# A change to a kernel

A Trainium2 kernel in raw Bass. Each change is traced through the code before it is run; then its result is given, and at the end why.

## The inputs

From the reference program:

~~~python
kernel_name = 'mk_gnn_resnorm_d4_gnn_r8_bff6a4'
~~~

The reference program's inputs, by name, type and shape:

~~~text
x: float32 [6250, 128]
src: int32 [106250]
dst: int32 [106250]
edge_weight1: float32 [106250, 1]
L0_gnn_W1: float32 [128, 128]
L0_gnn_b1: float32 [128]
L0_gnn_W2: float32 [128, 128]
L0_gnn_b2: float32 [128]
L0_gnn_W3: float32 [128, 128]
L0_gnn_b3: float32 [128]
L0_gnn_W4: float32 [128, 128]
L0_gnn_b4: float32 [128]
L1_gnn_W: float32 [256, 128]
L1_gnn_b: float32 [128]
L2_gnn_W: float32 [128, 384]
L2_gnn_b: float32 [128]
L3_gnn_theta_w: float32 [128, 128]
L3_gnn_phi_w: float32 [128, 128]
L3_gnn_fc1_w: float32 [128, 128]
L3_gnn_bn0_g: float32 [128]
L3_gnn_bn0_b: float32 [128]
L3_gnn_bn1_g: float32 [128]
L3_gnn_bn1_b: float32 [128]
~~~

## The kernel

This version passes the check below. Parts that the changes do not touch are left out, as marked.

~~~python
from contextlib import ExitStack
import concourse.bass as bass
from concourse import mybir
F32 = mybir.dt.float32
BF16 = mybir.dt.bfloat16
I32 = mybir.dt.int32
ALU = mybir.AluOpType
ACT = mybir.ActivationFunctionType
AX = mybir.AxisListType
P = 128
class Count:
    def __init__(self, eng, sem, K=0, i=0):
        self.eng, self.sem, self.K, self.i, self.n = eng, sem, K, i, 0
# ... lines 14 to 17 left out
    def wait(self, n=None):
        self.eng.wait_ge(self.sem, self.i * self.K + (self.n if n is None else n))
# ... lines 20 to 22 left out
    def turn(self, i):
        assert self.n in (0, self.K)
        self.i, self.n = i, 0
def gnn_kernel(nc, x, src, dst, edge_weight1, W1, b1, W2, b2, W3, b3, W4, b4, L1W, L1b, L2W, L2b,
               theta_w, phi_w, fc1_w, bn0_g, bn0_b, bn1_g, bn1_b, out):
    N, D = x.shape
    E = src.shape[0]
    NW = -(-N // P)
    NP = NW * P
    ZROW = NP
    EC = 2 * 8 * (-(-E // (P * 16)))
    EP = E // EC
    ER = E - EP * EC
    assert D == P and EP == P - 1 and 0 < ER < EC
    U = 8
    T = (E + NW * (P - 1)) // P
    T = -(-T // (2 * U)) * 2 * U
    TT = T + 2 * U
    assert EC * P - E <= (TT - T) * P
    TG = TT // P
    EB = -(-E // P)
    EL = E - (EB - 1) * P
    assert TG * P == TT and NW + 1 < T // (2 * U)
    ITERS = T // (2 * U)
    J = ITERS // 2
    assert ITERS % 2 == 1
    SLOTS = T * P
    EPS = 1e-5
    CW = 7
    NCH = NW // CW
    assert NCH * CW == NW
    TAIL = N - (NW - 1) * P
    C = CW * P
    LN = 3 * CW + 1
    KB, LNB = 3 + LN, 3 + 2 * CW
    KC, LNC = 1 + LN, 1 + 2 * CW
# ... lines 59 to 73 left out
    wdram = [nc.dram_tensor(f"window_of_tile_{k}", (P, TG), I32).ap() for k in "ds"]
# ... lines 75 to 77 left out
    with ctx:
# ... lines 79 to 83 left out
        cur = sb("cur", [P, NW, D])
# ... lines 85 to 88 left out
        accf = cur[:, :, :].rearrange("p a b -> p (a b)")
# ... lines 90 to 102 left out
        scratch = sb("scratch", [P, 4, C])
# ... lines 104 to 170 left out
        dsum = sb("dsum", [P, NCH])
# ... lines 172 to 179 left out
        b_ring = oh[:, 0, :, :].rearrange("p u c -> p (u c)")[:, 0:C]
# ... lines 181 to 191 left out
        rkq = [sem("rkq_d"), sem("rkq_s")]
        fl_v, fl_p = sem("flag_dve"), sem("flag_pe")
        ld_next, pairs_ok = sem("ld_next"), sem("pairs_ok")
        wc_ok, wc_st, wt_ld = [[sem(f"{n}_{k}") for k in "ds"] for n in ("wcol", "wcol_stored", "wtile_ld")]
# ... lines 196 to 198 left out
        sc_done = [[sem(f"sc_done_{k}{h}") for h in range(2)] for k in "ds"]
# ... lines 200 to 204 left out
        oh_ok = {k: [sem(f"{k}_oh{h}") for h in range(2)] for k in names + ["p5", "pc"]}
        mm_ok = {k: [sem(f"{k}_mm{h}") for h in range(2)] for k in names + ["pc"]}
        add_ok = {k: sem(f"{k}_add") for k in names + ["pc"]}
# ... lines 208 to 210 left out
        nv = {k: sem(f"n{k}_dve") for k in "ABCF"}
        na = {k: sem(f"n{k}_act") for k in "ABCDF"}
        npe = {k: sem(f"n{k}_pe") for k in "AB"}
        nst = {k: sem(f"n{k}_store") for k in "ABCE"}
        dn_v, dn_p, dn_a, d_sq = sem("norm_dve"), sem("norm_pe"), sem("norm_act"), sem("norm_squares")
        nv2, na2 = sem("nD2_dve"), sem("nD2_act")
        n_in, n_t, n_cp, n_y, n_m = [sem(f"nCD_{n}") for n in ("in", "turned", "copied", "y", "product")]
        chunks_before = {"C": 0, "D": NCH}
        e_t, e_cp, e_ab, e_s, e_mu = [sem(f"nE_{n}") for n in ("turned", "copied", "product", "split", "mean")]
        z2, p_add, c_ev = sem("acc2_zero"), sem("pc_add2"), sem("pc_evicted")
        wt_pe, wt_dve = sem("wt_pe"), sem("wt_dve")
        q_tr = [sem("p5_tr0"), sem("p5_tr1")]
        q_a = [sem("p5_a0"), sem("p5_a1")]
        q_t = [sem("p5_t0"), sem("p5_t1")]
        q_e = [sem("p5_e0"), sem("p5_e1")]
        q_sq = [sem("p5_sq0"), sem("p5_sq1")]
        q_cp = [sem("p5_cp0"), sem("p5_cp1")]
        q_st = [sem("p5_st0"), sem("p5_st1")]
        bn_v, bn_a, bn_p = sem("bn_dve"), sem("bn_act"), sem("bn_pe")
        b_ld = [[sem(f"b_ld{par}{h}") for h in range(2)] for par in range(2)]
        b_r = [sem("b_r0"), sem("b_r1")]
        b_mm = [sem("b_mm0"), sem("b_mm1")]
# ... lines 233 to 238 stand in the diff
        @block.sync
        def _(sp):
            sp.wait_ge(init_v, IV)
            for k, a in ((0, dst), (1, src)):
                sp.dma_start(key_i[0:EP, k, :], a[0:EP * EC].rearrange("(p c) -> p c", p=EP)).then_inc(ld_edges, 16)
                sp.dma_start(key_i[EP:P, k, 0:ER], a[EP * EC:E].rearrange("(p c) -> p c", p=1)).then_inc(ld_edges, 16)
            sp.dma_start(nxt[0:EP, :], dst[1:EP * EC + 1].rearrange("(p c) -> p c", p=EP)).then_inc(ld_next, 16)
            sp.dma_start(nxt[EP:P, 0:ER - 1], dst[EP * EC + 1:E].rearrange("(p c) -> p c", p=1)).then_inc(ld_next, 16)
            w = edge_weight1.rearrange("e o -> (e o)")
            sp.dma_start(wgt[0:EP, :], w[0:EP * EC].rearrange("(p c) -> p c", p=EP)).then_inc(ld_edges, 16)
            sp.dma_start(wgt[EP:P, 0:ER], w[EP * EC:E].rearrange("(p c) -> p c", p=1)).then_inc(ld_edges, 16)
            sp.dma_start(pairs[EB - 2:EB, :, :].rearrange("q k c -> q (k c)"), gidx[0][0:2, 0:4 * P]).then_inc(pairs_ok, 16)
            sp.wait_ge(pairs_ok, 16)
            for k, a in ((0, src), (2, dst)):
                sp.dma_start(pairs[0:EB - 1, k, :], a[0:E - EL].rearrange("(q c) -> q c", c=P)).then_inc(pairs_ok, 16)
                sp.dma_start(pairs[0:EB - 2, k + 1, :], a[P:E - EL].rearrange("(q c) -> q c", c=P)).then_inc(pairs_ok, 16)
                sp.dma_start(pairs[EB - 1:EB, k, 0:EL], a[E - EL:E].rearrange("(q c) -> q c", q=1)).then_inc(pairs_ok, 16)
                sp.dma_start(pairs[EB - 2:EB - 1, k + 1, 0:EL], a[E - EL:E].rearrange("(q c) -> q c", q=1)).then_inc(pairs_ok, 16)
# ... lines 257 to 278 left out
            def load_records(k):
                for h in range(2):
                    sp.wait_ge(sc_done[k][h], EC // 2 * 16)
                sp.dma_start(rec[k][:, :, :], (rec_dst, rec_src)[k].rearrange("(p t) r -> p t r", p=P)).then_inc(rec_ld[k], 16)
            window_rows(0)
            sp.wait_ge(fl_v, FLV)
            unsorted = sp.value_load(flag[0:1, 0:1], min_val=0, max_val=1)
# ... lines 286 to 299 stand in the diff
            with sp.Fori(0, ITERS) as i:
                for h in range(2):
# ... lines 302 to 309 stand in the diff
                        sp.wait_ge(b_r[h], j * 2 + (par - 1))
                    sp.dma_start(eb[par][:, h, :], e_store[j * 4 + (2 * (par - start) + h), :, :]).then_inc(b_ld[par][h], 16)
            load_e(0, 0, 0)
            load_e(0, 1, 0)
            with sp.Fori(1, J) as j:
# ... lines 315 to 318 left out
            with sp.Fori(J + 1, ITERS) as j:
                load_e(j, 0, ITERS)
                load_e(j, 1, ITERS)
            sp.wait_ge(nv["F"], NCH * KF)
            sp.dma_start(out[0:(NW - 1) * P, :].rearrange("(w p) f -> p w f", p=P), cur[:, 0:NW - 1, :]).then_inc(res_st, 16)
            sp.dma_start(out[(NW - 1) * P:N, :], cur[0:TAIL, NW - 1, :]).then_inc(res_st, 16)
            sp.wait_ge(res_st, 32)
        @block.gpsimd
        def _(pool):
# ... lines 328 to 332 left out
                      allow_small_or_imprecise_dtypes=True).then_inc(init, 1)
            pool.wait_ge(init_v, 5)
            pool.affine_select(out=ident[:, :], in_=ident[:, :], compare_op=ALU.not_equal, fill=1.0,
                               base=0, pattern=[[-1, P]], channel_multiplier=1).then_inc(init, 1)
            pool.affine_select(out=upper[:, :], in_=upper[:, :], compare_op=ALU.is_gt, fill=0.0,
# ... lines 338 to 346 stand in the diff
                        pool.sem_inc(taken, 1)
                        for u in range(U):
# ... lines 349 to 358 stand in the diff
                            pool.indirect_dma_start(
                                msg[:, h, u, 0:D], None, table,
                                bass.IndirectOffsetOnAxis(ap=idxr[:, h, u:u + 1], axis=0)).then_inc(g_got[name][h], 16)
            pool.wait_ge(filled, 32)
            pool.wait_ge(pairs_ok, 16 * 9)
# ... lines 364 to 368 left out
            with pool.Else():
                pool.wait_ge(sh_v, SHQ)
                for j in range(TG):
                    pool.indirect_dma_start(
                        blk[:, j, :, :].rearrange("p k c -> p (k c)"), None, pairs.rearrange("q k c -> q (k c)"),
                        bass.IndirectOffsetOnAxis(ap=blk_i[:, j:j + 1], axis=0)).then_inc(sh_got, 16)
            pool.wait_ge(tbl0, 32)
            gather("p1", mm_ok["p1"], U, ITERS)
            pool.wait_ge(pos_ready[1], 1)
            scatter(1, rec_src, 0, SCI // 2)
            pool.wait_ge(nst["A"], 16 * NCH)
            gather("p2", mm_ok["p2"], U, ITERS)
            scatter(1, rec_src, SCI // 2, SCI)
            pool.wait_ge(nst["B"], 16 * NCH)
# ... lines 383 to 389 stand in the diff
            pool.memset(acc2[:, :, :], 0.0).then_inc(z2, 1)
            pool.wait_ge(z2, 1)
# ... lines 392 to 400 stand in the diff
        @block.scalar
        def _(act):
            def signs_of(k, i, before):
                if before is not None:
                    act.wait_ge(sgn_ok, before)
                w = whalf[:, i:i + 1] if type(i) is int else whalf[:, bass.ds(i, 1)]
                o = sgn[:, k, i:i + 1] if type(i) is int else sgn[:, k, bass.ds(i, 1)]
# ... lines 408 to 411 left out
            with act.Fori(HC + 1, NW + 1) as i:
                signs_of(0, i, i - HC)
            act.wait_ge(rk[1], 2)
            with act.Fori(0, NW + 1) as i:
# ... lines 416 to 420 left out
            def index_ring(name, k, scale=False):
                for h in range(2):
                    act.copy(idxr[:, h, :], gidx[k][:, h * U:(h + 1) * U]).then_inc(g_idx[name], 1)
                with act.Fori(0, ITERS) as i:
                    for h in range(2):
                        act.wait_ge(g_got[name][h], i * (16 * U) + 16 * U)
                        act.copy(idxr[:, h, :], gidx[k][:, bass.ds(i * (2 * U) + (2 + h) * U, U)]).then_inc(g_idx[name], 1)
                        if scale:
                            for u in range(U):
                                act.activation(msg[:, h, u, 0:D], msg[:, h, u, 0:D], ACT.Copy,
                                               scale=rec[k][:, bass.ds(i * (2 * U) + (h * U + u), 1), 2]).then_inc(scaled[h], 1)
            act.wait_ge(unpacked[0], 1)
# ... lines 433 to 441 stand in the diff
                act.wait_ge(nv["A"], i * 2 + 2)
                act.activation(cur[:, bass.ds(i * CW, CW), :], y[:, :, :], ACT.Relu).then_inc(na["A"], 1)
            def ln_sqrt(sem_a, sem_v, i, K, k):
                act.wait_ge(sem_v, i * K + k)
# ... lines 446 to 452 stand in the diff
            index_ring("p3", 1, scale=True)
            def sage(p, last):
                def copy(i):
                    act.wait_ge(n_t, i * 2 + (2 * chunks_before[p] + 2))
                    act.copy(sT[:, :], psflat[:, 0:C]).then_inc(n_cp, 1)
                    act.copy(nT[:, :], psflat[:, 1024:1024 + C]).then_inc(n_cp, 1)
                copy(0)
                with act.Fori(0, NCH - 1) as i:
                    copy(i + 1)
                    last(i)
                last(NCH - 1)
# ... lines 464 to 475 stand in the diff
            act.wait_ge(dn_p, 1)
            act.activation(small[:, 4:5], psflat[:, 0:1], ACT.Sqrt).then_inc(dn_a, 1)
            def copy_x3(i):
                act.wait_ge(e_t, i + 1)
                act.copy(sT[:, :], psflat[:, 0:C]).then_inc(e_cp, 1)
# ... lines 481 to 488 stand in the diff
            ln_sqrt(na2, nv2, 0, KD2, LND2)
            copy_x3(0)
            ln_sqrt(na2, nv2, 1, KD2, LND2)
            with act.Fori(1, NCH - 1) as i:
                split_chunk(i - 1)
                copy_x3(i)
                ln_sqrt(na2, nv2, i + 1, KD2, LND2)
            split_chunk(NCH - 2)
            copy_x3(NCH - 1)
            split_chunk(NCH - 1)
            act.wait_ge(bn_v, 4)
            for h in range(2):
                act.wait_ge(g_got["p4"][h], ITERS * 16 * U)
# ... lines 502 to 512 stand in the diff
                    act.wait_ge(g_got["p5"][h], i * (16 * U) + 16 * U)
                    act.copy(idxr[:, h, :], gidx[0][:, bass.ds(i * (2 * U) + (2 + h) * U, U)]).then_inc(g_idx["p5"], 1)
            act.wait_ge(bn_v, 6)
            act.activation(small[:, 5:6], small[:, 6:7], ACT.Sqrt, bias=epsc[:, :]).then_inc(bn_a, 1)
            act.wait_ge(bn_v, 8)
            act.activation(small[:, 8:9], bn[:, 1:2], ACT.Relu).then_inc(bn_a, 1)
            def relu_e(h, j, par):
                act.wait_ge(b_ld[par][h], j * 16 + 16)
                if type(j) is not int or j + par > 0:
# ... lines 522 to 526 left out
            with act.Fori(1, J) as j:
                for par in range(2):
                    for h in range(2):
                        relu_e(h, j, par)
            for h in range(2):
                relu_e(h, J, 0)
# ... lines 533 to 541 stand in the diff
                for h in range(2):
                    if h == 0:
                        relu_e(1, j, par)
                    elif not last:
# ... lines 546 to 552 stand in the diff
                        c_evict(i - 1)
            relu_e(0, J, 1)
            c_turn(J, 1, first=True)
            with act.Fori(J + 1, ITERS - 1) as j:
                c_turn(j, 0)
                c_turn(j, 1)
            c_turn(ITERS - 1, 0)
            c_turn(ITERS - 1, 1, last=True)
            c_evict(ITERS - 1)
            with act.Fori(0, NCH) as i:
# ... lines 563 to 568 stand in the diff
            pe.matmul(PS[:, 5, 0:1], ones[:, :], small[:, 5:6], start=True, stop=True).then_inc(fl_p, 1)
            def count_sums(k):
                if k == 0:
                    pe.wait_ge(rkl, HC)
                pe.wait_ge(rk[k], CN[k])
# ... lines 574 to 593 left out
                return PS[:, 3 * h + u // 3, (u % 3) * D1:(u % 3 + 1) * D1]
            def segsum(name):
                with pe.Fori(0, ITERS) as i:
                    for h in range(2):
                        pe.wait_ge(oh_ok[name][h], i + 1)
# ... lines 599 to 605 stand in the diff
            def turn_chunk(to, frm):
                for j in range(CW):
                    mm = pe.transpose(psflat[:, to + j * P:to + (j + 1) * P], frm[:, j * P:(j + 1) * P], ident[:, :])
                return mm
            def conv(p, wa, wb, kv, s_step):
# ... lines 611 to 620 stand in the diff
                    mm.then_inc(npe[p], 1)
            def sage(p, ws_x, w_n):
                def turn(i):
                    pe.wait_ge(n_in, i * 2 + (2 * chunks_before[p] + 2))
                    turn_chunk(0, s_ring).then_inc(n_t, 1)
# ... lines 626 to 632 stand in the diff
                            pe.matmul(o, sT[:, j * P:(j + 1) * P], wx, start=(n == 0), stop=False)
                        mm = pe.matmul(o, nT[:, j * P:(j + 1) * P], w_n, start=False, stop=True)
                    mm.then_inc(n_m, 1)
                turn(0)
                with pe.Fori(0, NCH - 1) as i:
                    product(i)
                    turn(i + 1)
                product(NCH - 1)
            segsum("p1")
            conv("A", wA[0], wA[1], 2, 1)
            segsum("p2")
            conv("B", wA[2], wA[3], KB, 1)
            segsum("p3")
            sage("C", [wL1[:, 0, :]], wL1[:, 1, :])
# ... lines 647 to 660 left out
            def e_mean(i, first=False, last=False):
                pe.wait_ge(e_s, i * 3 + 3)
                for j in range(CW):
                    pe.matmul(psflat[:, 3072:3073], s2a[:, j * P:(j + 1) * P], deg_dst[:, bass.ds(i * CW + j, 1)],
                              start=(first and j == 0), stop=False, skip_group_check=True)
                    mm = pe.matmul(psflat[:, 3072:3073], b_ring[:, j * P:(j + 1) * P], deg_src[:, bass.ds(i * CW + j, 1)],
                                   start=False, stop=(last and j == CW - 1), skip_group_check=True)
                mm.then_inc(e_mu, 1)
# ... lines 669 to 673 left out
            with pe.Fori(2, NCH) as i:
                e_turn(i)
                e_mean(i - 1)
                e_product(i)
            e_mean(NCH - 1, last=True)
            pe.wait_ge(bn_v, 3)
            pe.matmul(PS[:, 7, 0:P], ones[:, :], diag[:, :], start=True, stop=True).then_inc(bn_p, 1)
            pe.wait_ge(bn_v, 4)
# ... lines 682 to 708 stand in the diff
            pe.wait_ge(bn_v, BNV + 2)
            pe.transpose(PS[:, 6, 0:P], fcs[:, :], ident[:, :]).then_inc(bn_p, 1)
            pe.transpose(PS[0:3, 6, P:2 * P], small[:, 24:27], ident[:, :]).then_inc(bn_p, 1)
# ... lines 712 to 718 stand in the diff
                    mm = pe.matmul(o, ones3[:, :], shrow[:, :], start=False, stop=True)
                mm.then_inc(b_mm[h], 1)
            def c_turn(i, last=False):
# ... lines 722 to 730 stand in the diff
                    mm.then_inc(mm_ok["pc"][h], 1)
            c_product(0, 0)
            with pe.Fori(0, ITERS - 1) as i:
                c_turn(i)
            c_turn(ITERS - 1, last=True)
        @block.vector
        def _(dve):
# ... lines 738 to 777 left out
            def count(k):
                c = cc[k]
                if k == 0:
                    dve.tensor_scalar(scan[:, 0, :], winf[0][:, :], wnum[:, 0:1], None, ALU.is_equal, ALU.add,
                                      accum_out=cnt[:, 0:1]).then_inc(rkl, 1)
                    with dve.Fori(1, HC) as i:
                        dve.wait_ge(rkl, i)
                        dve.tensor_scalar(scan[:, 0, :], winf[0][:, :], wnum[:, bass.ds(i, 1)], None, ALU.is_equal, ALU.add,
                                          accum_out=cnt[:, bass.ds(i, 1)]).then_inc(rkl, 1)
# ... lines 787 to 799 left out
                c.link(dve.memset(off[:, NW:NW + 1], float(T)))
# ... lines 801 to 807 left out
            def records(k):
                c, r = cc[k], (raw, raw_s)[k]
                lo = mask[:, 0, :]
                c.link(dve.tensor_scalar(lo, key_i[:, k, :], P - 1, None, ALU.bitwise_and))
                c.inc(dve.tensor_copy(r[:, :, 1], lo))
                c.inc(dve.tensor_copy(r[:, :, 0], key_i[:, 1 - k, :]))
# ... lines 814 to 833 stand in the diff
                c.inc(dve.tensor_copy(scan[:, 0, :], lo))
                c.link(dve.tensor_copy(scan[:, 1, :], hi))
                dve.scalar_tensor_tensor(out=pos[:, k, :], in0=scan[:, 0, :], scalar=float(TT), in1=scan[:, 1, :],
                                         op0=ALU.mult, op1=ALU.add).then_inc(pos_ready[k], 1)
                dve.wait_ge(pos_ready[k], 1)
            def long_way():
                records(0)
                with dve.Fori(0, NW + 1) as i:
# ... lines 842 to 883 left out
                dve.wait_ge(filled, 32)
                for k in range(2):
                    c.link(dve.tensor_copy(rec[0][:, :, k].rearrange("l (p j) -> l j p", j=TG),
                                           psflat[:, k * 1024:k * 1024 + TT].rearrange("l (j p) -> l j p", j=TG)))
            def windows(k, h, i):
# ... lines 889 to 903 stand in the diff
                return PS[:, 3 * h + u // 3, (u % 3) * D1:(u % 3 + 1) * D1].rearrange("p (o c) -> p o c", o=1)
            def ahead(name, k, got, width):
                one_hots(name, k, 0, 0, mm_ok[name])
                def turn(i, last=False, rank=False):
                    if rank:
                        place_mask(1, i)
                    for h in range(2):
                        ws = windows(k, h, i)
                        if not (last and h):
                            one_hots(name, k, 1 - h, i + h, mm_ok[name])
                        add_windows(name, h, i, ws, got, width)
                        if rank:
                            (place_scan, place_take)[h](1, i)
                if name == "p1":
                    with dve.Fori(0, NW + 1) as i:
                        turn(i, rank=True)
                with dve.Fori(NW + 1 if name == "p1" else 0, ITERS - 1) as i:
                    turn(i)
                turn(ITERS - 1, last=True)
            z = Count(dve, acc_zero)
            def segsum(name, k):
                if k:
                    dve.wait_ge(rec_ld[k], 16)
# ... lines 927 to 933 stand in the diff
                long_way()
            with dve.Else():
                short_way()
            dve.tensor_copy(gidx[0][:, :], rec[0][:, :, 0]).then_inc(unpacked[0], 1)
            dve.wait_ge(unpacked[0], 1)
# ... lines 939 to 955 left out
            ps3 = psflat[:, 2048:2048 + C].rearrange("p (j c) -> p j c", j=CW)
            def ln(c, i, sem_a, a_val):
                for j in range(CW):
                    c.inc(dve.bn_stats(lnst[:, j, :], y[:, j, :]))
                c.wait()
                dve.sem_inc(vtaken, 1)
                for j in range(CW):
                    c.inc(dve.bn_aggr(lnmv[:, j, :], lnst[:, j, :]))
                dve.wait_ge(sem_a, a_val)
                c.link(dve.reciprocal(lnrs[:, :], lnsd[:, :]))
                for j in range(CW):
                    c.inc(dve.tensor_scalar(cur[:, bass.ds(i * CW + j, 1), :], y[:, j:j + 1, :], lnmv[:, j, 0:1],
                                            lnrs[:, j:j + 1], ALU.subtract, ALU.mult))
                c.wait()
            dve.wait_ge(tbl0, 32)
            segsum("p1", 0)
            place_end(1)
            dv = Count(dve, n_pass["A"])
            dv.link(dve.tensor_copy(deg_dst[:, :], acc[:, :, D]))
# ... lines 975 to 996 stand in the diff
                cc.link(dve.tensor_scalar(rdeg[:, :], deg[:, :], 1.0, None, ALU.max))
                cc.link(dve.reciprocal(rdeg[:, :], rdeg[:, :]))
            def sage(p, out_of):
                def inputs(i):
                    ch = bass.ds(i * CW, CW)
                    dve.wait_ge(n_t, i * 2 + 2 * chunks_before[p])
                    dve.sem_inc(vtaken, 1)
                    dve.tensor_copy(s3, cur[:, ch, :]).then_inc(n_in, 1)
# ... lines 1005 to 1007 left out
                def outputs(i):
                    dve.wait_ge(n_m, i + (chunks_before[p] + 1))
                    out_of(i)
                inputs(0)
                with dve.Fori(0, NCH - 1) as i:
                    inputs(i + 1)
                    outputs(i)
                outputs(NCH - 1)
            segsum("p3", 1)
            dv = Count(dve, n_pass["C"])
            dv.link(dve.tensor_copy(deg_src[:, :], acc[:, :, D]))
            reciprocal_degree(dv, deg_src)
# ... lines 1020 to 1026 stand in the diff
            sage("C", out_c)
            dve.wait_ge(nv["C"], KC * NCH)
            segsum("p4", 0)
# ... lines 1030 to 1042 stand in the diff
            def x3_chunk(i):
                c = Count(dve, nv2, KD2, i)
                ch = bass.ds(i * CW, CW)
                c.link(dve.scalar_tensor_tensor(out=y[:, :, :], in0=x0[:, ch, :], scalar=small[:, 10:11],
                                                in1=cur[:, ch, :], op0=ALU.mult, op1=ALU.add))
                ln(c, i, na2, i + 1)
                dve.wait_ge(e_t, i)
                dve.sem_inc(vtaken, 1)
                c.inc(dve.tensor_copy(s3, cur[:, ch, :]))
                assert c.n == KD2
            x3_chunk(0)
            with dve.Fori(1, NCH) as i:
# ... lines 1055 to 1064 stand in the diff
            c.link(dve.tensor_tensor(x0[:, :, :], x0[:, :, :],
                                     PS[:, 7, 0:P].rearrange("p (o c) -> p o c", o=1).to_broadcast([P, NW, D]),
                                     ALU.subtract))
            with dve.Fori(0, ITERS) as i:
# ... lines 1069 to 1079 stand in the diff
            dve.wait_ge(bn_a, 1)
            c.link(dve.reciprocal(small[:, 12:13], small[:, 5:6]))
            c.link(dve.tensor_tensor(scale0, small[:, 12:13], bn[:, 0:1], ALU.mult))
            dve.wait_ge(bn_p, 2)
            c.link(dve.tensor_copy(small[:, 13:14], PS[:, 7, 0:1]))
            with dve.Fori(0, ITERS) as i:
                for h in range(2):
                    dve.wait_ge(b_mm[h], i + 1)
# ... lines 1088 to 1094 stand in the diff
            c.link(dve.scalar_tensor_tensor(out=small[:, 19:20], in0=small[:, 18:19], scalar=EMPTY / E,
                                            in1=small[:, 16:17], op0=ALU.mult, op1=ALU.add))
            c.link(dve.tensor_tensor(small[:, 18:19], small[:, 13:14], small[:, 19:20], ALU.subtract))
            c.link(dve.tensor_tensor(small[:, 18:19], small[:, 18:19], small[:, 18:19], ALU.mult))
            c.link(dve.tensor_scalar(small[:, 21:22], small[:, 17:18], SLOTS / E, None, ALU.mult))
            c.link(dve.scalar_tensor_tensor(out=small[:, 14:15], in0=small[:, 18:19], scalar=-EMPTY / SLOTS,
# ... lines 1101 to 1114 left out
            t.link(dve.tensor_copy(small[:, 25:26], shcol[:, 1:2]))
            c.link(dve.tensor_tensor(small[:, 26:27], small[:, 27:28], small[:, 25:26], ALU.subtract))
            dve.wait_ge(bn_p, 4)
            c.link(dve.tensor_copy(fcsT[:, :], PS[:, 6, 0:P]))
            c.link(dve.tensor_copy(shrow[:, :], PS[0:3, 6, P:2 * P]))
# ... lines 1120 to 1128 stand in the diff
                if not last:
                    one_hots("pc", 0, 0, i + 1, mm_ok["pc"])
            one_hots("pc", 0, 0, 0, mm_ok["pc"])
# ... lines 1132 to 1139 stand in the diff
                c.link(dve.tensor_tensor(n3, acc[:, ch, 0:D], acc2[:, ch, :], ALU.add))
                c.link(dve.tensor_tensor(n3, n3,
                                         rdeg[:, ch].rearrange("p (j o) -> p j o", o=1).to_broadcast([P, CW, D]), ALU.mult))
                c.link(dve.tensor_tensor(n3, n3, cur[:, ch, :], ALU.add))
                c.link(dve.scalar_tensor_tensor(out=y[:, :, :], in0=n3, scalar=0.0, in1=cur[:, ch, :],
                                                op0=ALU.max, op1=ALU.add))
                ln(c, i, na["F"], i + 1)
# ... lines 1147 to 1166 left out
~~~

## The check

Each version is built for the chip and then run in the instruction-level simulator with its race detector on. The run must end, and the outputs must be finite and agree with the reference within bounds. A version can fail by a data race, a semaphore race, a deadlock, NaN or inf, wrong values, a read of memory that it has not written, or a refusal by the build. The simulator fills memory that was never written with NaN and refuses most reads of bytes that still belong to an earlier tile. The race detector takes semaphore waits and drains, with what follows from them, as order. Queue order serves between TensorE's matmuls and transposes, except in the row-tile case below; on another engine it does not order a compute instruction's write after an earlier compute instruction's read, whatever the distance. It also counts as data races, when nothing orders them, two engines on one PSUM bank and 32-partition quadrant, reads included; two matmuls from different row tiles of one tiling mode into one bank and quadrant; and two Pool instructions in which different Q7 cores both read or both write the same 16 partitions, the cores being counted from each operand's start partition. A wait on an engine's compute instruction covers its earlier compute instructions. Most reads of SBUF or PSUM bytes last written under another tensor's name are refused, padding included.

## Change 1, to the kernel above

~~~diff
--- before.py
+++ after.py
@@ -233,6 +233,11 @@
         b_bn = [sem("b_bn0"), sem("b_bn1")]
         c_y = [sem("c_y0"), sem("c_y1")]
         res_st = sem("res_st")
+        H0 = 1
+        started = [n_y, e_mu, d_sq, p_add, c_ev, nst["E"], na["A"], na["B"], na["D"], npe["A"], npe["B"]]
+        started += rkq + list(add_ok.values())
+        for pair in list(mm_ok.values()) + [q_e, q_st, q_t, q_sq, b_bn, c_y]:
+            started += pair
         scale0, mu0, mfc, sh1 = small[:, 0:1], small[:, 1:2], small[:, 2:3], small[:, 3:4]
         def cols8(i, h):
             return bass.ds(i * (2 * U) + h * U, U)
@@ -286,14 +291,14 @@
             with sp.If(unsorted == 1):
                 load_records(0)
             window_rows(1)
-            def store_chunks(ph_, ready, K, sem_, src_of):
+            def store_chunks(ready, K, before, sem_, src_of):
                 with sp.Fori(0, NCH) as i:
-                    sp.wait_ge(ready, i * K + K)
+                    sp.wait_ge(ready, i * K + (K + before))
                     sp.dma_start(table_w[:, bass.ds(i * CW, CW), :], src_of(i)).then_inc(sem_, 16)
-            store_chunks("A", na["A"], 3, nst["A"], lambda i: cur[:, bass.ds(i * CW, CW), :])
-            store_chunks("B", nv["B"], KB, nst["B"], lambda i: cur[:, bass.ds(i * CW, CW), :])
+            store_chunks(na["A"], 3, H0, nst["A"], lambda i: cur[:, bass.ds(i * CW, CW), :])
+            store_chunks(nv["B"], KB, 0, nst["B"], lambda i: cur[:, bass.ds(i * CW, CW), :])
             load_records(1)
-            store_chunks("C", nv["C"], KC, nst["C"], lambda i: cur[:, bass.ds(i * CW, CW), :])
+            store_chunks(nv["C"], KC, 0, nst["C"], lambda i: cur[:, bass.ds(i * CW, CW), :])
             with sp.Fori(0, NCH) as i:
                 sp.wait_ge(e_s, i * 3 + 3)
                 sp.dma_start(table_w[:, bass.ds(i * CW, CW), :], b_ring.rearrange("p (j c) -> p j c", j=CW)).then_inc(nst["E"], 16)
@@ -302,8 +307,8 @@
                     sp.wait_ge(q_cp[h], i + 1)
                     sp.dma_start(e_store[i * 2 + h, :, :], el[:, h, :]).then_inc(q_st[h], 16)
             for h in range(2):
-                sp.wait_ge(q_st[h], ITERS * 16)
-                sp.wait_ge(q_e[h], ITERS)
+                sp.wait_ge(q_st[h], ITERS * 16 + H0)
+                sp.wait_ge(q_e[h], ITERS + H0)
             def load_e(j, par, start):
                 for h in range(2):
                     if type(j) is not int or j > 0:
@@ -338,9 +343,10 @@
                                base=0, pattern=[[1, P]], channel_multiplier=-1).then_inc(init, 1)
             pool.memset(epsc[:, :], EPS).then_inc(init, 1)
             def scatter(k, r, a, b):
-                with pool.Fori(a, b) as i:
+                def turn(i):
                     for h in range(2):
-                        pool.wait_ge(sc_done[k][h], i * (16 * U))
+                        if type(i) is not int:
+                            pool.wait_ge(sc_done[k][h], i * (16 * U))
                         pool.tensor_copy(posr[:, h, :], pos[:, k, cols8(i, h)]).then_inc(sc_ring[k], 1)
                         pool.tensor_copy(recr[k][:, h, :, 0:2 + k], (raw, raw_s)[k][:, cols8(i, h), 0:2 + k]).then_inc(sc_ring[k], 1)
                         pool.wait_ge(sc_ring[k], i * 4 + (2 * h + 2))
@@ -349,10 +355,14 @@
                             pool.indirect_dma_start(
                                 r, bass.IndirectOffsetOnAxis(ap=posr[:, h, u:u + 1], axis=0),
                                 recr[k][:, h, u, :], None).then_inc(sc_done[k][h], 16)
+                if a == 0:
+                    turn(0)
+                with pool.Fori(max(a, 1), b) as i:
+                    turn(i)
             def gather(name, free, n, iters):
                 with pool.Fori(0, iters) as i:
                     for h in range(2):
-                        pool.wait_ge(free[h], i)
+                        pool.wait_ge(free[h], i + H0)
                         pool.wait_ge(g_idx[name], i * 2 + (h + 1))
                         pool.sem_inc(taken, 1)
                         for u in range(n):
@@ -383,7 +393,7 @@
             gather("p3", mm_ok["p3"], U, ITERS)
             pool.wait_ge(nst["C"], 16 * NCH)
             gather("p4", mm_ok["p4"], U, ITERS)
-            pool.wait_ge(nst["E"], 16 * NCH)
+            pool.wait_ge(nst["E"], 16 * NCH + H0)
             gather("p5", q_e, U, ITERS)
             for h in range(2):
                 pool.wait_ge(q_a[h], ITERS * U)
@@ -392,9 +402,9 @@
             with pool.Fori(0, ITERS) as i:
                 ws = nc.values_load_multi_w_load_instructions(
                     wtile[0][0:1, cols8(i, 1)], engines=[mybir.EngineType.Pool], min_val=0, max_val=NW - 1)[1]
-                pool.wait_ge(c_ev, i + 1)
+                pool.wait_ge(c_ev, i + 1 + H0)
                 for u in range(U):
-                    pool.wait_ge(p_add, i * U + u)
+                    pool.wait_ge(p_add, i * U + u + H0)
                     pool.sem_inc(taken, 1)
                     a = acc2[:, bass.ds(ws[u], 1), :]
                     pool.tensor_tensor(a, a, ev[:, u:u + 1, :], ALU.add).then_inc(p_add, 1)
@@ -433,9 +443,9 @@
             index_ring("p1", 0)
             def conv(p, b, last):
                 with act.Fori(0, NCH) as i:
-                    act.wait_ge(npe[p], i * 3 + 1)
+                    act.wait_ge(npe[p], i * 3 + 1 + H0)
                     act.copy(sT[:, :], psflat[:, 0:C]).then_inc(na[p], 1)
-                    act.wait_ge(npe[p], i * 3 + 2)
+                    act.wait_ge(npe[p], i * 3 + 2 + H0)
                     act.activation(nT[:, :], psflat[:, 1024:1024 + C], ACT.Relu, bias=b[:, :]).then_inc(na[p], 1)
                     last(i)
             def relu_h1(i):
@@ -446,7 +456,7 @@
                 act.activation(lnsd[:, :], lnmv[:, :, 1], ACT.Sqrt, bias=epsc[:, :]).then_inc(sem_a, 1)
             act.wait_ge(ld_w, 16 * 19)
             conv("A", bcol[0], relu_h1)
-            act.wait_ge(na["A"], 3 * NCH)
+            act.wait_ge(na["A"], 3 * NCH + H0)
             index_ring("p2", 0)
             conv("B", bcol[1], lambda i: ln_sqrt(na["B"], nv["B"], i, KB, LNB))
             unpack(1)
@@ -464,12 +474,12 @@
             sage("C", lambda i: ln_sqrt(na["C"], nv["C"], i, KC, LNC))
             index_ring("p4", 0)
             def tanh_d(i):
-                act.wait_ge(n_y, i + (NCH + 1))
+                act.wait_ge(n_y, i + (NCH + 1) + H0)
                 act.activation(x0[:, bass.ds(i * CW, CW), :], y[:, :, :], ACT.Tanh).then_inc(na["D"], 1)
-                act.wait_ge(na["D"], i + 1)
+                act.wait_ge(na["D"], i + 1 + H0)
                 if type(i) is int:
                     act.wait_ge(dn_v, 1)
-                act.wait_ge(d_sq, i)
+                act.wait_ge(d_sq, i + H0)
                 act.activation(oh[:, 0, 0:CW, :], x0[:, bass.ds(i * CW, CW), :], ACT.Square,
                                accum_out=dsum[:, bass.ds(i, 1)]).then_inc(d_sq, 1)
             sage("D", tanh_d)
@@ -481,8 +491,8 @@
             def split_chunk(i):
                 ab = psflat[:, 1024:1024 + 2 * C].rearrange("p (j c) -> p j c", j=CW)
                 act.wait_ge(e_ab, i + 1)
-                act.wait_ge(e_mu, i)
-                act.wait_ge(nst["E"], i * 16)
+                act.wait_ge(e_mu, i + H0)
+                act.wait_ge(nst["E"], i * 16 + H0)
                 act.copy(s2a[:, :].rearrange("p (j c) -> p j c", j=CW), ab[:, :, 0:D]).then_inc(e_s, 1)
                 act.copy(x0[:, bass.ds(i * CW, CW), :], ab[:, :, 0:D]).then_inc(e_s, 1)
                 act.copy(b_ring.rearrange("p (j c) -> p j c", j=CW), ab[:, :, D:2 * D]).then_inc(e_s, 1)
@@ -502,11 +512,11 @@
                 act.copy(idxr[:, h, :], gidx[0][:, h * U:(h + 1) * U]).then_inc(g_idx["p5"], 1)
             with act.Fori(0, ITERS) as i:
                 for h in range(2):
-                    act.wait_ge(q_e[h], i)
+                    act.wait_ge(q_e[h], i + H0)
                     act.wait_ge(q_tr[h], i + 1)
                     act.copy(ohT[:, h, :, :], PS[:, 2 * h:2 * h + 2, :].rearrange("p b (u c) -> p (b u) c", c=P)).then_inc(q_t[h], 1)
-                    act.wait_ge(q_e[h], i + 1)
-                    act.wait_ge(q_st[h], i * 16)
+                    act.wait_ge(q_e[h], i + 1 + H0)
+                    act.wait_ge(q_st[h], i * 16 + H0)
                     e = psflat[:, (4 + 2 * h) * 512:(6 + 2 * h) * 512]
                     act.copy(el[:, h, :], e).then_inc(q_cp[h], 1)
                     act.activation(rT[:, h, :], e, ACT.Square, accum_out=sq[:, bass.ds(i * 2 + h, 1)]).then_inc(q_sq[h], 1)
@@ -533,9 +543,9 @@
             act.wait_ge(bn_v, BNV)
             act.activation(small[:, 15:16], small[:, 14:15], ACT.Sqrt, bias=epsc[:, :]).then_inc(bn_a, 1)
             def c_evict(i):
-                act.wait_ge(mm_ok["pc"][1], i + 1)
+                act.wait_ge(mm_ok["pc"][1], i + 1 + H0)
                 if type(i) is not int or i > 0:
-                    act.wait_ge(p_add, i * U)
+                    act.wait_ge(p_add, i * U + H0)
                 act.copy(ev, PS[:, 6:8, :].rearrange("p b (u c) -> p (b u) c", c=D)).then_inc(c_ev, 1)
             def c_turn(j, par, first=False, last=False):
                 i = j * 2 + (par - ITERS)
@@ -546,7 +556,7 @@
                         relu_e(0, j if par == 0 else j + 1, 1 - par)
                     act.wait_ge(b_mm[h], j * 2 + (par + 1))
                     if not first:
-                        act.wait_ge(mm_ok["pc"][h], i)
+                        act.wait_ge(mm_ok["pc"][h], i + H0)
                     act.activation(msg[:, h, :, 0:D], PS[:, 2 * h:2 * h + 2, :].rearrange("p b (u c) -> p (b u) c", c=D),
                                    ACT.Relu).then_inc(c_y[h], 1)
                     if not h and not first:
@@ -563,6 +573,8 @@
                 ln_sqrt(na["F"], nv["F"], i, KF, LNF)
         @block.tensor
         def _(pe):
+            for s in started:
+                pe.sem_inc(s, H0)
             pe.wait_ge(init, 6)
             pe.wait_ge(init_v, IV)
             pe.wait_ge(fl_v, 2)
@@ -599,7 +611,7 @@
                         pe.wait_ge(g_got[name][h], (i + 1) * (16 * U))
                         if name == "p3":
                             pe.wait_ge(scaled[h], i * U + U)
-                        pe.wait_ge(add_ok[name], i * (2 * U))
+                        pe.wait_ge(add_ok[name], i * (2 * U) + H0)
                         for u in range(U):
                             mm = pe.matmul(slot(h, u), oh[:, h, u, :], msg[:, h, u, :], start=True, stop=True)
                         mm.then_inc(mm_ok[name][h], 1)
@@ -611,10 +623,10 @@
                 with pe.Fori(0, NCH) as i:
                     pe.wait_ge(nv[p], i * kv + s_step)
                     turn_chunk(0, s_ring).then_inc(npe[p], 1)
-                    pe.wait_ge(na[p], i * 3 + 1)
+                    pe.wait_ge(na[p], i * 3 + 1 + H0)
                     pe.matmul(psflat[:, 1024:1536], wa[:, :], sT[:, 0:512], start=True, stop=True)
                     pe.matmul(psflat[:, 1536:1024 + C], wa[:, :], sT[:, 512:C], start=True, stop=True).then_inc(npe[p], 1)
-                    pe.wait_ge(na[p], i * 3 + 2)
+                    pe.wait_ge(na[p], i * 3 + 2 + H0)
                     for j in range(CW):
                         mm = pe.matmul(psflat[:, 2048 + j * P:2048 + (j + 1) * P], nT[:, j * P:(j + 1) * P], wb[:, :],
                                        start=True, stop=True)
@@ -626,7 +638,7 @@
                     turn_chunk(1024, n_ring).then_inc(n_t, 1)
                 def product(i):
                     pe.wait_ge(n_cp, i * 2 + (2 * chunks_before[p] + 2))
-                    pe.wait_ge(n_y, i + chunks_before[p])
+                    pe.wait_ge(n_y, i + chunks_before[p] + H0)
                     for j in range(CW):
                         o = psflat[:, 2048 + j * P:2048 + (j + 1) * P]
                         for n, wx in enumerate(ws_x):
@@ -682,27 +694,27 @@
             with pe.Fori(0, ITERS) as i:
                 for h in range(2):
                     pe.wait_ge(oh_ok["p5"][h], i + 1)
-                    pe.wait_ge(q_t[h], i)
+                    pe.wait_ge(q_t[h], i + H0)
                     for u in range(U):
                         mm = pe.transpose(PS[:, 2 * h + u // 4, (u % 4) * P:(u % 4 + 1) * P], oh[:, h, u, :], ident[:, :])
                     mm.then_inc(q_tr[h], 1)
-                    pe.wait_ge(q_t[h], i + 1)
+                    pe.wait_ge(q_t[h], i + 1 + H0)
                     pe.wait_ge(q_a[h], i * U + U)
                     pe.wait_ge(g_got["p5"][h], (i + 1) * (16 * U))
-                    pe.wait_ge(q_sq[h], i)
+                    pe.wait_ge(q_sq[h], i + H0)
                     for u in range(U):
                         o = PS[:, 4 + 2 * h + u // 4, (u % 4) * P:(u % 4 + 1) * P]
                         pe.matmul(o, abuf[:, h, u, :], ohT[:, h, u, :], start=True, stop=False)
                         mm = pe.matmul(o, msg[:, h, u, 0:D], ident[:, :], start=False, stop=True)
                     mm.then_inc(q_e[h], 1)
             for h in range(2):
-                pe.wait_ge(q_sq[h], ITERS)
+                pe.wait_ge(q_sq[h], ITERS + H0)
             pe.wait_ge(bn_a, 2)
             pe.matmul(PS[:, 7, 0:1], fcT[:, :], small[:, 8:9], start=True, stop=True).then_inc(bn_p, 1)
             with pe.Fori(0, ITERS) as i:
                 for h in range(2):
                     pe.wait_ge(b_r[h], i + 1)
-                    pe.wait_ge(b_bn[h], i * 2)
+                    pe.wait_ge(b_bn[h], i * 2 + H0)
                     for s in range(2):
                         mm = pe.matmul(PS[:, 2 * h + s, :], fcT[:, :], rT[:, h, s * 512:(s + 1) * 512], start=True, stop=True)
                     mm.then_inc(b_mm[h], 1)
@@ -712,7 +724,7 @@
             pe.wait_ge(bn_v, BNV + 4)
             def c_product(h, i):
                 pe.wait_ge(b_r[h], i + (ITERS + 1))
-                pe.wait_ge(c_y[h], i)
+                pe.wait_ge(c_y[h], i + H0)
                 for u in range(U):
                     o = PS[:, 2 * h + u // 4, (u % 4) * P:(u % 4 + 1) * P]
                     pe.matmul(o, rT[:, h, u * P:(u + 1) * P], fcsT[:, :], start=True, stop=False)
@@ -722,9 +734,9 @@
                 for h in range(2):
                     if not (last and h):
                         c_product(1 - h, i + h)
-                    pe.wait_ge(c_y[h], i + 1)
+                    pe.wait_ge(c_y[h], i + 1 + H0)
                     pe.wait_ge(oh_ok["pc"][h], i + 1)
-                    pe.wait_ge(c_ev if h else add_ok["pc"], i if h else i * U)
+                    pe.wait_ge(c_ev if h else add_ok["pc"], (i if h else i * U) + H0)
                     for u in range(U):
                         mm = pe.matmul(PS[:, 4 + 2 * h + u // 4, (u % 4) * P:(u % 4 + 1) * P], oh[:, h, u, :],
                                        msg[:, h, u, 0:D], start=True, stop=True)
@@ -814,20 +826,20 @@
                 c.inc(dve.tensor_copy(r[:, :, 2], wgt[:, :]))
                 c.wait()
             def place_mask(k, i):
-                dve.wait_ge(rkq[k], i * 3)
+                dve.wait_ge(rkq[k], i * 3 + H0)
                 dve.tensor_scalar(mask[:, 0, :], winf[k][:, :], wnum[:, bass.ds(i, 1)], None, ALU.is_equal).then_inc(rkq[k], 1)
             def place_scan(k, i):
-                dve.wait_ge(rkq[k], i * 3 + 1)
+                dve.wait_ge(rkq[k], i * 3 + 1 + H0)
                 dve.tensor_tensor_scan(scan[:, 0, :], mask[:, 0, :], zeros_e[:, :], off[:, bass.ds(i, 1)],
                                        ALU.add, ALU.add).then_inc(rkq[k], 1)
             def place_take(k, i):
-                dve.wait_ge(rkq[k], i * 3 + 2)
+                dve.wait_ge(rkq[k], i * 3 + 2 + H0)
                 dve.sem_inc(vtaken, 1)
                 dve.copy_predicated(posf[:, :], mask[:, 0, :], scan[:, 0, :]).then_inc(rkq[k], 1)
             def place_end(k):
                 c = cc[k]
                 lo, hi = mask[:, 0, :], mask[:, 1, :]
-                dve.wait_ge(rkq[k], 3 * (NW + 1))
+                dve.wait_ge(rkq[k], 3 * (NW + 1) + H0)
                 c.link(dve.tensor_copy(pos[:, k, :], posf[:, :]))
                 c.inc(dve.tensor_scalar(lo, pos[:, k, :], P - 1, None, ALU.bitwise_and))
                 c.link(dve.tensor_scalar(hi, pos[:, k, :], 7, None, ALU.arith_shift_right))
@@ -889,15 +901,15 @@
                 return nc.values_load_multi_w_load_instructions(
                     wtile[k][0:1, cols8(i, h)], engines=[mybir.EngineType.DVE], min_val=0, max_val=NW - 1)[1]
             def one_hots(name, k, h, i, free):
-                dve.wait_ge(free[h], i)
+                dve.wait_ge(free[h], i + H0)
                 dve.tensor_tensor(oh[:, h, :, :],
                                   col[:, :].rearrange("p (o c) -> p o c", o=1).to_broadcast([P, U, P]),
                                   rec[k][:, cols8(i, h), 1:2].to_broadcast([P, U, P]),
                                   ALU.is_equal).then_inc(oh_ok[name][h], 1)
             def add_windows(name, h, i, ws, got, width):
-                dve.wait_ge(mm_ok[name][h], i + 1)
+                dve.wait_ge(mm_ok[name][h], i + 1 + H0)
                 for u in range(U):
-                    dve.wait_ge(add_ok[name], i * (2 * U) + (h * U + u))
+                    dve.wait_ge(add_ok[name], i * (2 * U) + (h * U + u) + H0)
                     a = acc[:, bass.ds(ws[u], 1), 0:width]
                     dve.tensor_tensor(a, a, got(h, u), ALU.add).then_inc(add_ok[name], 1)
             def slot(h, u):
@@ -927,7 +939,7 @@
                 dve.wait_ge(wt_ld[k], 16)
                 z.link(dve.memset(acc[:, :, :], 0.0))
                 ahead(name, k, slot, D1)
-                dve.wait_ge(add_ok[name], T)
+                dve.wait_ge(add_ok[name], T + H0)
             count(0)
             unsorted = dve.value_load(flag[0:1, 0:1], min_val=0, max_val=1)
             with dve.If(unsorted == 1):
@@ -975,22 +987,22 @@
             with dve.Fori(0, NCH) as i:
                 c = Count(dve, nv["A"], 2, i)
                 ch = bass.ds(i * CW, CW)
-                dve.wait_ge(npe["A"], i * 3)
+                dve.wait_ge(npe["A"], i * 3 + H0)
                 c.inc(dve.tensor_tensor(s3, x0[:, ch, :], acc[:, ch, 0:D], ALU.add))
-                dve.wait_ge(npe["A"], i * 3 + 3)
-                dve.wait_ge(na["A"], i * 3)
+                dve.wait_ge(npe["A"], i * 3 + 3 + H0)
+                dve.wait_ge(na["A"], i * 3 + H0)
                 c.inc(dve.tensor_tensor(y[:, :, :], ps3, brc(brow[0]), ALU.add))
-            dve.wait_ge(na["A"], 3 * NCH)
+            dve.wait_ge(na["A"], 3 * NCH + H0)
             segsum("p2", 0)
             with dve.Fori(0, NCH) as i:
                 c = Count(dve, nv["B"], KB, i)
                 ch = bass.ds(i * CW, CW)
-                dve.wait_ge(npe["B"], i * 3)
+                dve.wait_ge(npe["B"], i * 3 + H0)
                 c.inc(dve.tensor_tensor(s3, cur[:, ch, :], acc[:, ch, 0:D], ALU.add))
-                dve.wait_ge(npe["B"], i * 3 + 3)
+                dve.wait_ge(npe["B"], i * 3 + 3 + H0)
                 c.link(dve.tensor_tensor(y[:, :, :], ps3, brc(brow[1]), ALU.add))
                 c.link(dve.tensor_tensor(y[:, :, :], y[:, :, :], x0[:, ch, :], ALU.add))
-                ln(c, i, na["B"], i * 3 + 3)
+                ln(c, i, na["B"], i * 3 + (3 + H0))
                 assert c.n == KB
             dve.wait_ge(nv["B"], KB * NCH)
             def reciprocal_degree(cc, deg):
@@ -1020,7 +1032,7 @@
             def out_c(i):
                 c = Count(dve, nv["C"], KC, i)
                 dve.tensor_tensor(y[:, :, :], ps3, brc(bL1), ALU.add).then_inc(n_y, 1)
-                dve.wait_ge(n_y, i + 1)
+                dve.wait_ge(n_y, i + 1 + H0)
                 c.link(dve.tensor_tensor(y[:, :, :], y[:, :, :], cur[:, bass.ds(i * CW, CW), :], ALU.add))
                 ln(c, i, na["C"], i + 1)
                 assert c.n == KC
@@ -1030,13 +1042,13 @@
             dv = Count(dve, n_pass["D"])
             reciprocal_degree(dv, deg_dst)
             def out_d(i):
-                dve.wait_ge(na["D"], i)
+                dve.wait_ge(na["D"], i + H0)
                 dve.tensor_tensor(y[:, :, :], ps3, brc(bL2), ALU.add).then_inc(n_y, 1)
             sage("D", out_d)
-            dve.wait_ge(na["D"], NCH)
+            dve.wait_ge(na["D"], NCH + H0)
             c = Count(dve, dn_v)
             c.link(dve.tensor_scalar(x0[:, NW - 1, :], x0[:, NW - 1, :], small[:, 20:21], None, ALU.mult))
-            dve.wait_ge(d_sq, NCH)
+            dve.wait_ge(d_sq, NCH + H0)
             c.link(dve.tensor_reduce(small[:, 7:8], dsum[:, :], AX.X, ALU.add))
             dve.wait_ge(dn_a, 1)
             c.link(dve.reciprocal(small[:, 10:11], small[:, 4:5]))
@@ -1055,10 +1067,10 @@
                 x3_chunk(i)
             z.link(dve.memset(acc[:, :, :], 0.0))
             c = Count(dve, bn_v)
-            dve.wait_ge(e_mu, NCH)
+            dve.wait_ge(e_mu, NCH + H0)
             c.link(dve.tensor_copy(mu0, psflat[:, 3072:3073]))
             dve.wait_ge(e_s, 3 * NCH)
-            dve.wait_ge(nst["E"], 16 * NCH)
+            dve.wait_ge(nst["E"], 16 * NCH + H0)
             c.link(dve.tensor_scalar(mfc, mu0, 1.0 / E, None, ALU.mult))
             c.inc(dve.tensor_scalar(diag[:, :], ident[:, :], mfc, None, ALU.mult))
             dve.wait_ge(bn_p, 1)
@@ -1069,11 +1081,11 @@
                 for h in range(2):
                     ws = windows(0, h, i)
                     one_hots("p5", 0, h, i, q_tr)
-                    dve.wait_ge(q_e[h], i)
+                    dve.wait_ge(q_e[h], i + H0)
                     for u in range(U):
                         dve.tensor_copy(abuf[:, h, u:u + 1, :], x0[:, bass.ds(ws[u], 1), :]).then_inc(q_a[h], 1)
             for h in range(2):
-                dve.wait_ge(q_sq[h], ITERS)
+                dve.wait_ge(q_sq[h], ITERS + H0)
             c.link(dve.tensor_reduce(small[:, 11:12], sq[:, :], AX.X, ALU.add))
             c.link(dve.tensor_scalar(small[:, 6:7], small[:, 11:12], 1.0 / E, None, ALU.mult))
             assert c.n == 6
@@ -1088,7 +1100,7 @@
                     for s in range(2):
                         dve.bn_stats(stats[:, bass.ds(i * 4 + (2 * h + s), 1), :], PS[:, 2 * h + s, :]).then_inc(b_bn[h], 1)
             for h in range(2):
-                dve.wait_ge(b_bn[h], 2 * ITERS)
+                dve.wait_ge(b_bn[h], 2 * ITERS + H0)
             c.link(dve.bn_aggr(small[:, 16:18], stats[:, :, :].rearrange("p a b -> p (a b)")))
             EMPTY = SLOTS - E
             c.link(dve.tensor_tensor(small[:, 18:19], small[:, 16:17], small[:, 13:14], ALU.subtract))
@@ -1120,9 +1132,9 @@
             def pc_turn(i, last=False):
                 one_hots("pc", 0, 1, i, mm_ok["pc"])
                 ws = windows(0, 0, i)
-                dve.wait_ge(mm_ok["pc"][0], i + 1)
+                dve.wait_ge(mm_ok["pc"][0], i + 1 + H0)
                 for u in range(U):
-                    dve.wait_ge(add_ok["pc"], i * U + u)
+                    dve.wait_ge(add_ok["pc"], i * U + u + H0)
                     a = acc[:, bass.ds(ws[u], 1), 0:D]
                     g = PS[:, 4 + u // 4, (u % 4) * P:(u % 4 + 1) * P].rearrange("p (o c) -> p o c", o=1)
                     dve.tensor_tensor(a, a, g, ALU.add).then_inc(add_ok["pc"], 1)
@@ -1132,8 +1144,8 @@
             with dve.Fori(0, ITERS - 1) as i:
                 pc_turn(i)
             pc_turn(ITERS - 1, last=True)
-            dve.wait_ge(add_ok["pc"], ITERS * U)
-            dve.wait_ge(p_add, ITERS * U)
+            dve.wait_ge(add_ok["pc"], ITERS * U + H0)
+            dve.wait_ge(p_add, ITERS * U + H0)
             with dve.Fori(0, NCH) as i:
                 c = Count(dve, nv["F"], KF, i)
                 ch = bass.ds(i * CW, CW)
~~~

### Trace

1. Hunks in order.
- Setup: `H0 = 1` and a list `started`. It holds n_y, e_mu, d_sq, p_add, c_ev, nst["E"], na A/B/D, npe A/B, rkq, every add_ok, every mm_ok pair, and the pairs q_e, q_st, q_t, q_sq, b_bn, c_y.
- SP: `store_chunks` takes `before`, which is H0 for na["A"] and 0 for nv["B"] and nv["C"]. The final q_st and q_e waits gain H0.
- Pool: `scatter` peels its first trip and drops the wait there. `gather` waits `free[h] >= i + H0`. The nst["E"], c_ev and p_add waits gain H0.
- Activation: waits on npe, na, n_y, d_sq, e_mu, nst["E"], q_e, q_st, mm_ok["pc"] and p_add gain H0.
- PE: a new first loop, `pe.sem_inc(s, H0)`. Waits on add_ok, na, n_y, q_t, q_sq, b_bn, c_y and c_ev gain H0.
- DVE: rkq, `one_hots` (`free[h]`), `add_windows`, npe, na, n_y, d_sq, e_mu, nst["E"], q_e, q_sq, b_bn, mm_ok, add_ok and p_add waits gain H0.
No buffer, PSUM bank or shape changes.

2. Start-up on PE. `for s in started: pe.sem_inc(s, H0)` stands before `pe.wait_ge(init, 6)`, so it waits for nothing. Every listed semaphore reaches 1. Can another engine's increment stand in for PE's? For rkq, DVE first does `dve.wait_ge(rkq[k], i * 3 + H0)`, which is 1 at i=0, and only then makes its own increment, so PE's is the only one that can meet it. `place_scan` waits for 2, which is PE's 1 plus the mask's 1; `place_take` waits for 3. Trip 1 begins at 4. The end is 3*(NW+1)+1. Closed by the first wait at 1.

3. mm_ok and add_ok in p1 to p4. `one_hots(name, k, 0, 0, mm_ok[name])` waits for 1, PE's start value. PE waits oh_ok >= 1, then `add_ok >= 0 + H0`, also met by its own start, and its matmuls lift mm_ok[h] to 2. `add_windows` at i=0 waits for mm_ok >= 2, then add_ok >= 1, 2 and so on up to 16 over both halves. PE at i=1 waits add_ok >= 17, which is 16 adds plus 1. At the end `T + H0` equals ITERS*16+1. The Pool's `free[h] >= i + H0` shifts by the same 1. Closed.

4. conv. DVE waits npe["A"] >= 1, writes s3, and PE transposes, giving npe 2. Activation waits 0*3+1+1 = 2 and copies, giving na 2. PE waits na >= 2, and its product gives npe 3. Activation waits 3, giving na 3. PE waits 3, giving npe 4. DVE waits npe >= 4 and na >= 1. The Relu gives na 4, and SP's store waits 0*3+3+1 = 4. Trip i adds 3 throughout. In B, `ln(..., i * 3 + (3 + H0))` is 4 at i=0, matching two copies plus one sqrt plus 1. `ln_sqrt` for A, C, D2 and F waits on nv, which is not started and not shifted. Closed.

5. sage, tanh and E. n_y starts at 1. PE's `product(0)` of C waits n_y >= 1, `out_c` makes it 2 and waits for 2. For D, `tanh_d(0)` waits NCH+1+1, which is NCH additions from C, one from D, plus 1. na["D"] and d_sq begin at 1, and their waits are i+1 and, after the tanh, i+2. e_mu: `split_chunk(0)` waits 1, and `e_mean` adds one a chunk. The final wait is NCH+1. These agree.

6. nst["E"] and q_st mix a PE increment of 1 with DMA increments of 16. The Trainium skill's DMA page says a DMA's semaphore must be 0 at first DMA use, and that a DMA's increments may arrive one by one up to 16. Can a partial arrival pass a wait? `split_chunk(i)` waits i*16+1. With PE's 1 present before any store (the store follows e_s, which follows this wait at 1), 16i+1 needs every one of i stores in full. One store is in flight at a time, since chunk i's split waits for store i-1. So the counts are exact. Whether the builder objects to a DMA semaphore that starts at 1 is not shown; the arithmetic gives no early pass.

7. scatter. For `a == 0`, `turn(0)` uses integers: cols8(0, h) gives the same slice form as `one_hots(..., 0, 0, ...)` already uses. The dropped wait was for 0. The second call with a = SCI//2 uses `max(a, 1)`, the same range. sc_ring waits 2 and 4 at i=0. Closed.

8. `one_hots` is a shared helper: its wait is now `dve.wait_ge(free[h], i + H0)`. Which semaphores are passed as `free`? mm_ok[name] in `ahead`, mm_ok["pc"] in pc, and in p5 `one_hots("p5", 0, h, i, q_tr)`. Is q_tr started? The list ends `[q_e, q_st, q_t, q_sq, b_bn, c_y]`; q_tr is its own pair, `q_tr = [sem("p5_tr0"), sem("p5_tr1")]`, and is neither there nor among the mm_ok values. So q_tr begins at 0.

9. p5 by hand, i=0, h=0. DVE waits q_tr[0] >= 0 + 1 = 1 before it writes oh and before it increments oh_ok["p5"][0]. PE, the printed incrementer of q_tr, does `pe.wait_ge(oh_ok["p5"][h], i + 1)`, so it waits oh_ok["p5"][0] >= 1, and only after that `mm.then_inc(q_tr[h], 1)`. DVE waits for PE's transposes; PE waits for DVE's one-hots. Activation stands at q_tr[0] >= 1 too. Could a left-out line raise q_tr? The Activation reader, unchanged at `q_tr[h], i + 1`, takes value 1 to mean that the first transposes are done, so an extra increment would break that reading. The cycle holds on every schedule.

10. Remaining places. pc: c_ev starts at 1; PE's h=1 waits i+1, Pool i+2, Activation's p_add i*U+1; Pool's own p_add goes 1, 2, ..., and DVE ends at ITERS*U+1. b_bn: PE waits i*2+1, two bn_stats per half. c_y: 1 at start, `c_product` i+1, `c_turn` i+2. mm_ok["pc"]: `c_turn` waits i+1, `c_evict` i+2. All agree, but they stand after p5 on their queues.

11. Weighing. The shifted counts up to p5 agree, each first wait being met only by PE's start increment, so no earlier data or semaphore race follows from the printed lines. At p5's first trip DVE and PE wait on each other for ever, because the shared helper shifted a wait on q_tr while q_tr was left out of `started`. The lesser doubt is a builder objection to the DMA semaphores of step 6. The forecast is a deadlock at the start of p5.

Verdict before the run: it deadlocks (chance of passing: 3 in 100).

### Result

The version deadlocked.

~~~text
DeadlockException: Deadlock detected!
simulate(): machine quiescent with 6 timeline(s) still parked — deadlock:
  Core 0: DVE waits for PE, PE waits for DVE.
  The program has branches, so an instruction said to be still to come may never run.
  Core 0: DVE is stuck at I-8187 (FusedRegOps, just before kernel.py:905): p5_tr0 (Sem226) is 0 and must be >= 1. PE I-2806 (Matmult, kernel.py:699) would add 1, but comes 8 instructions after I-2798, where PE is stuck.
  Core 0: PE is stuck at I-2798 (EventSemaphore, just before kernel.py:699): p5_oh0 (Sem165) is 0 and must be >= 1. DVE I-6868 (TensorTensor, kernel.py:905) would add 1, but comes 1 instruction after I-8187, where DVE is stuck.
  Core 0: ACT is stuck at I-1898 (TensorCopy, kernel.py:517): p5_tr0 (Sem226) is 0 and must be >= 1. PE I-2806 (Matmult, kernel.py:699) would add 1, but comes 8 instructions after I-2798, where PE is stuck.
  Core 0: PL is stuck at I-7722 (FusedRegOps, just before kernel.py:369): p5_e0 (Sem232) is 1 and must be >= 2. PE I-2834 (Matmult, kernel.py:708) would add 1, but comes 28 instructions after I-2798, where PE is stuck.
  Core 0: SP is stuck at I-7682 (FusedRegOps, just before kernel.py:308): p5_cp0 (Sem236) is 0 and must be >= 1. ACT I-1907 (TensorCopy, kernel.py:521) would add 1, but comes 3 instructions after I-1898, where ACT is stuck.
~~~

## Trying a fix

Steps 8 and 9 found it: p5_tr0 (Sem226) is `q_tr[0]`, at 0 where `one_hots` needs 1, and p5_oh0 (Sem165) holds PE. A repair must start `q_tr` too and shift its Activation reader, leaving the shared helper uniform; no other printed wait shows the slip.

~~~diff
--- before.py
+++ after.py
@@ -237,5 +237,5 @@
         started = [n_y, e_mu, d_sq, p_add, c_ev, nst["E"], na["A"], na["B"], na["D"], npe["A"], npe["B"]]
         started += rkq + list(add_ok.values())
-        for pair in list(mm_ok.values()) + [q_e, q_st, q_t, q_sq, b_bn, c_y]:
+        for pair in list(mm_ok.values()) + [q_tr, q_e, q_st, q_t, q_sq, b_bn, c_y]:
             started += pair
         scale0, mu0, mfc, sh1 = small[:, 0:1], small[:, 1:2], small[:, 2:3], small[:, 3:4]
@@ -514,5 +514,5 @@
                 for h in range(2):
                     act.wait_ge(q_e[h], i + H0)
-                    act.wait_ge(q_tr[h], i + 1)
+                    act.wait_ge(q_tr[h], i + 1 + H0)
                     act.copy(ohT[:, h, :, :], PS[:, 2 * h:2 * h + 2, :].rearrange("p b (u c) -> p (b u) c", c=P)).then_inc(q_t[h], 1)
                     act.wait_ge(q_e[h], i + 1 + H0)
~~~

PE's start makes q_tr 1, so DVE's first one-hots proceed; the first transposes make it 2, which Activation now awaits. Trip i keeps both counts one above the old ones, and PE's next increment follows both reads through oh_ok and q_t. The remaining risk is an unshifted wait in a left-out line, or a fault after p5 that the deadlock hid, such as in q_st or the pc loop; the printed counts there agree. Chance of passing: 90 in 100.

The patched version passed the check.

The run bears out the cause: p5 and the pc loop behind it now end without a race; the patched version was not run on a chip. The patch cures the cycle, adds no wait, and gives up no part of the change: `q_tr` now starts at 1 like its fellows. Its two hunks were run only together, so the need for the second rests on the printed counts. The "must" above is too strict: a wait left unshifted for this one caller of `one_hots` would also end the cycle (not run).

## Why change 1 failed

The rule comes from the code and the run: a wait whose threshold is raised by one needs one more increment that does not itself wait for it, here a start of 1, and each other wait on that semaphore has to move with it to keep its meaning. Before the change the first wait asked for `q_tr` >= 0, which holds at once.

A chip would hang as well (not run): the Trainium skill's page on hangs lists an unsatisfiable set of semaphore waits as a cause.

The trace in hindsight. The forecast was right; steps 8 and 9 decided it, by listing the helper's callers and following the two waits round.

Step 4 is false in "`ln_sqrt` for A, C, D2 and F": the printed calls are for B, C, D2 and F, and A runs `relu_h1`. Its "two copies plus one sqrt" is one copy and one Relu activation plus the sqrt; the total of 4 stands. Step 5's "after the tanh, i+2" holds for `na["D"]`; `d_sq` is waited at i+1.

Step 9's denial of another `q_tr` increment was inferred across left-out lines; the message's 0 settles it. Step 6's doubt about `nst["E"]` and `q_st` starting at 1 is settled for the build and the simulator, since the patched version keeps both; a chip was not run, and the rule that step 6 quotes from the DMA page still speaks against it there.

Step 11's "each first wait being met only by PE's start increment" is false for `na["A"]` and `na["B"]`: the first wait there, PE's, asks for 2 and so counts an Activation copy too. The counts still agree.

To carry over. When a wait inside a shared helper is shifted by a start value, list every semaphore passed to that helper and check that each one either gets the start increment, with its other waits shifted too, or keeps an unshifted wait.
